# A change to a kernel

A Trainium2 kernel in Tile. Each change is traced through the code before it is run; then its result is given, and at the end why.

## The inputs

The reference program's inputs, by name, type and shape:

~~~text
x: float32 [4, 8, 512, 512]
L0_conv_Wq: float32 [512, 512]
L0_conv_bnq_g: float32 [512]
L0_conv_bnq_b: float32 [512]
L0_conv_bnq_m: float32 [512]
L0_conv_bnq_v: float32 [512]
L0_conv_Wk: float32 [512, 512]
L0_conv_bnk_g: float32 [512]
L0_conv_bnk_b: float32 [512]
L0_conv_bnk_m: float32 [512]
L0_conv_bnk_v: float32 [512]
L0_conv_Wv: float32 [512, 512]
L0_conv_bnv_g: float32 [512]
L0_conv_bnv_b: float32 [512]
L0_conv_bnv_m: float32 [512]
L0_conv_bnv_v: float32 [512]
L0_conv_Wp: float32 [512, 512]
L0_conv_bnp_g: float32 [512]
L0_conv_bnp_b: float32 [512]
L0_conv_bnp_m: float32 [512]
L0_conv_bnp_v: float32 [512]
L0_conv_bias_table: float32 [1023, 8]
L0_conv_gate_scale: float32 [512]
L0_conv_gate_shift: float32 [512]
L1_conv_w: float32 [8, 1, 13, 13]
L2_conv_weight: float32 [8, 8, 3, 3]
L2_conv_bias: float32 [8]
L3_conv_weight: float32 [8, 8, 3, 3]
L3_conv_bias: float32 [8]
~~~

## The kernel

This version passes the check below. Parts that the changes do not touch are left out, as marked.

~~~python
import math
from contextlib import ExitStack
import numpy as np
import concourse.bass as bass
import concourse.tile as tile
from concourse import bass_isa, mybir
from concourse._compat import with_exitstack
from concourse.masks import make_identity
F32 = mybir.dt.float32
BF16 = mybir.dt.bfloat16
F16 = mybir.dt.float16
F32R = mybir.dt.float32r
F8 = mybir.dt.float8e4
AF = mybir.ActivationFunctionType
ALU = mybir.AluOpType
AX = mybir.AxisListType
PSUM = bass.MemoryType.PSUM
P = 128
T, B, N, D, H = 4, 8, 512, 512, 8
DH = D // H
NC = N // P
SQ = 32
G = 4
PAIR = B // G
EPS = 1e-5
MAX_Q = 127.0
ROUND = 12582912.0
K1, R1 = 13, 6
PH, NV = 4, D // 4
W1_IN, W1_OUT = 28, 16
W1_N = N // W1_OUT
X1_R, X1_U = N + 2 * R1, (D + 2 * R1) // PH
SHIFTS = 4
# ... lines 34 to 36 left out
OCT, QUAD = 8, 4
HALF, QP = P // 2, P // 4
W2_N = N // W2_ROWS
N_PREP = W2_N // 2 + 1
N_3 = W2_N // 2 + 1
LAG = 2
RING = W2_N + 2 * LAG + 5
BN = [f"L0_conv_bn{n}_{s}" for n in "qkvp" for s in "gbmv"]
COLS = BN + ["L0_conv_gate_scale", "L0_conv_gate_shift"]
def shape_constants():
# ... lines 47 to 49 left out
    ind = (group[:, None] == np.arange(G)).astype(np.float32)
    same = (group[:, None] == group[None, :]).astype(np.float32)
    slide = np.zeros((K1, PH, W1_IN + W1_OUT - 1, PH), np.float32)
    for d in range(K1):
        slide[d, np.arange(PH), W1_OUT - 1 + d, np.arange(PH)] = 1
    eye = np.zeros((P // PH, PH, SHIFTS, W1_OUT, PH), np.float32)
    for o in range(W1_OUT):
        for f in range(PH):
            eye[o + R1, (f + R1) % PH, (f + R1) // PH, o, f] = 1
    inside = (p // B != OCT - 1).astype(np.float32)[:, None]
    c128 = np.concatenate([block, same, ind, inside, eye.reshape(P, -1)], 1)
    def rows(n, first_out, slots):
        into = np.zeros((3, B, 2, n, n, B), np.float32)
        for o in range(n):
            for k in range(2):
                for i, row in enumerate(slots):
                    dy = row + k * n - (o + first_out) + 1
                    if 0 <= dy < 3:
                        into[dy, np.arange(B), k, o, i, np.arange(B)] = 1
        return into.reshape(3 * B, -1)
    c24 = np.concatenate([rows(OCT, 0, [*range(OCT - 1), -1]), rows(QUAD, 1, range(QUAD))], 1)
    return c128, slide.reshape(K1, -1), c24
@with_exitstack
def network(ctx: ExitStack, tc: tile.TileContext, i: dict, out: bass.AP):
    nc = tc.nc
    x_in = i["x"]
    x1d = [[tc.dram_tile([X1_R, PH * X1_U], F32, name=f"x1_{t}_{b}") for b in range(B)] for t in range(T)]
    x2d = [tc.dram_tile([N * B, D], F32, name=f"x2_{t}") for t in range(T)]
    const = ctx.enter_context(tc.tile_pool(name="const", bufs=1))
    small = ctx.enter_context(tc.tile_pool(name="small", bufs=2))
    block = const.tile([P, P], F32, name="block")
    nc.gpsimd.dma_start(block, i["c128"][:, :P])
    ident = const.tile([P, P], F32, name="ident")
    make_identity(nc, ident)
    n_half = PAIR * N * 2
    avg = const.tile([P, P], F32, name="avg")
    nc.vector.memset(avg, 1.0 / n_half)
    avg_quarter = const.tile([P, P], F32, name="avg_quarter")
    nc.vector.memset(avg_quarter, 0.5 / n_half)
    neg_half = const.tile([P, 4 * G], F32, name="neg_half")
    nc.vector.memset(neg_half, -0.5)
    def group_steps(stats, n_groups, n, mask, weights, psum, name, n_each=D // 2, bufs=2, then=None):
        mean, m2 = stats[:, :, :, 1], stats[:, :, :, 2]
        gs = [P, n_groups]
        buf = small.tile([P, n_groups, n], F32, tag="gbuf", name=f"gbuf_{name}")
        part_sum = small.tile(gs, F32, tag="gsum", name=f"gsum_{name}")
        m = small.tile(gs, F32, tag=f"gmean_{bufs}", name=f"gmean_{name}", bufs=bufs)
        r = small.tile(gs, F32, tag=f"grstd_{bufs}", name=f"grstd_{name}", bufs=bufs)
        masks = mask.unsqueeze(1).to_broadcast([P, n_groups, n]) if mask is not None else None
        def over_partitions(src):
            nc.vector.tensor_reduce(part_sum, src, AX.X, ALU.add)
            yield
            ps = psum.tile(gs, F32, tag="misc", name=f"gps_{name}")
            nc.tensor.matmul(ps, lhsT=weights, rhs=part_sum, start=True, stop=True)
            yield
            return ps
        if mask is None:
            nc.vector.tensor_copy(m, (yield from over_partitions(mean)))
        else:
            nc.vector.tensor_mul(buf, mean, masks)
            nc.vector.tensor_copy(m, (yield from over_partitions(buf)))
        if then is not None:
            then(m)
        nc.vector.tensor_sub(buf, mean, m.unsqueeze(2).to_broadcast([P, n_groups, n]))
        nc.vector.tensor_mul(buf, buf, buf)
        nc.vector.scalar_tensor_tensor(
            buf, m2, 1.0 / n_each, buf, op0=ALU.mult, op1=ALU.add
        )
        if mask is not None:
            nc.vector.tensor_mul(buf, buf, masks)
        nc.vector.tensor_scalar_add(r, (yield from over_partitions(buf)), EPS)
        nc.gpsimd.tensor_tensor(r, r, neg_half[:, :n_groups], op=ALU.pow)
        return m, r
    def group_stats(*args, **kwargs):
        steps = group_steps(*args, **kwargs)
        while True:
            try:
                next(steps)
            except StopIteration as end:
                return end.value
    r1 = const.tile([P, G, T], F32, name="r1")
    mr1 = const.tile([P, G, T], F32, name="mr1")
    band1d = tc.dram_tile([K1_P, W1_OUT * B * SHIFTS * PH], F32, name="band1d")
    w_sum = const.tile([P, B], F32, name="w_sum")
    def norm1(g, psum):
        m, r = group_stats(
            st1[g].rearrange("p t b c k (h z) -> p t (b c k h) z", z=3), T, PAIR * NC * 4, None,
            avg_quarter, psum, f"x1_{g}", n_each=D // 4,
        )
        nc.vector.tensor_copy(r1[:, g, :], r)
        nc.vector.tensor_mul(mr1[:, g, :], m, r)
    first = ctx.enter_context(ExitStack())
    shared = first.enter_context(tc.tile_pool(name="shared", bufs=1))
    st1 = [shared.tile([P, T, PAIR, NC, 2, 6], F32, name=f"st1_{g}") for g in range(2)] * 2
    with ExitStack() as s:
        head = layer0(
            s, tc, i, x_in, x1d, ident, block, avg, group_stats, st1, norm1, band1d, r1, w_sum, shared
        )
    def pool(name, bufs=1, **where):
        return tc.tile_pool(name=name, bufs=bufs, reuse_waits="tile", **where)
    late = ctx.enter_context(pool("late", side="right"))
    c_late = late.tile([P, P + G + 1], F32, name="c_late")
    nc.gpsimd.dma_start(c_late, i["c128"][:, P : 2 * P + G + 1])
    avg_same, ind, inside = c_late[:, :P], c_late[:, P : P + G], c_late[:, P + G :]
    nc.vector.tensor_scalar_mul(avg_same, avg_same, 1.0 / n_half)
    m2 = late.tile([P, T, G], F32, name="m2")
    r2 = late.tile([P, T, G], F32, name="r2")
    most = late.tile([P, G], F32, name="most")
    early = {
        "x": ctx.enter_context(pool("x2", 7, side="right")),
        "y": ctx.enter_context(pool("y2", 2, side="right")),
        "o": ctx.enter_context(pool("o3", 6, side="right")),
    }
    with ExitStack() as s:
        ps_1 = s.enter_context(pool("ps_2", space=PSUM))
        st2 = s.enter_context(pool("st2")).tile(
            [P, T, B, W1_N // 2 // N_PS1, 6], F32, name="st2"
        )
        layer1 = Layer1(
            s, tc, x1d, x2d, avg, group_steps, r1, mr1, st2, m2, r2, most, w_sum, head, ps_1, pool
        )
        layer1.group(0)
# ... lines 172 to 187 left out
):
    nc = tc.nc
    half_scale = 0.5 / math.sqrt(D)
    ps_mm = s.enter_context(tc.tile_pool(name="ps_mm", bufs=7, space=PSUM))
    ps_1 = s.enter_context(tc.tile_pool(name="ps_1", bufs=1, space=PSUM))
    wpool = s.enter_context(tc.tile_pool(name="w0", bufs=1))
    n_x1 = W1_N * X1_U
    wv = shared.tile([P, NC * D], F32, tag="v", name="w_v")
    wkq = shared.tile([P, max(2 * NC * D, n_x1)], F32, tag="kq", name="w_kq")
# ... lines 197 to 200 left out
    eye = shared.tile([K1_P, SHIFTS, M1], F32, name="eye")
    c_twice = {n: wpool.tile([P, D], F32, name=f"c2_{n}") for n in "vkp"}
    toep = [wpool.tile([P, H, 3, N // 2 + P], BF16, name=f"toep_{j}") for j in range(3)]
    wpT = [wpool.tile([P, NC, D], F32R, name=f"wp_{j}") for j in range(2)]
    cols = wpool.tile([P, len(COLS), NC], F32, name="cols")
    a_half = wpool.tile([P, 4, NC], F32, name="a_half")
    c_half = wpool.tile([P, 4, NC], F32, name="c_half")
    xp = s.enter_context(tc.tile_pool(name="x0", bufs=4))
    xqp = s.enter_context(tc.tile_pool(name="xq0", bufs=1))
    small0 = s.enter_context(tc.tile_pool(name="s0", bufs=4))
    x1p = s.enter_context(tc.tile_pool(name="x1p", bufs=2))
    state = s.enter_context(tc.tile_pool(name="state", bufs=1))
    work = s.enter_context(tc.tile_pool(name="work", bufs=1))
    def load_weights(n, engine):
        rows = i[f"wT_{n}"].rearrange("(q c a) e -> q a c e", c=NC, a=SQ)
        for q in range(P // SQ):
            engine.dma_start(wT[n][q * SQ : (q + 1) * SQ], rows[q])
    nc.scalar.dma_start(cols.rearrange("p a b -> p (a b)"), i["cols"])
    bn = cols[:, :16, :].rearrange("p (n s) c -> p n s c", s=4)
    def batch_norms():
        neg_half = wpool.tile([P, 4, NC], F32, name="nh0")
# ... lines 222 to 234 left out
    def as_rows_of(cols, rows):
        n = cols.shape[1]
        ps = ps_mm.tile([n, P], F32, tag="mm", name="ps_rows")
        nc.tensor.transpose(ps, cols, ident)
        nc.scalar.copy(rows[:n], ps)
        return rows[:n]
    def rows_of():
        return work.tile([P, 2, P], F32, tag="kvb", name="rows", bufs=2)
    def along_free(rows, j):
        n = rows.shape[0]
        ps = ps_mm.tile([P, D], F32, tag="mm", name="ps_free")
        for c in range(NC):
            at = NC * j + c
            nc.tensor.matmul(
                ps[:, c * P : (c + 1) * P], lhsT=ident[:n, at : at + 1].to_broadcast([n, P]),
                rhs=rows, start=True, stop=True,
            )
        return ps
    def phases(x):
        return x.rearrange("p (v g) -> p g v", g=PH)
    def prepare_in(n):
        j = "qkvp".index(n)
        scale = along_free(a_rows, j)
        for k in range(NC):
            nc.vector.tensor_mul(wT[n][:, k, :], wT[n][:, k, :], scale)
        return nc.scalar.mul(c_twice[n], along_free(c_rows, j), 2.0).ins
    n_h, n_u = N - 1, toep[0].shape[3]
    def split_bias():
        parts = tc.dram_tile([3, H * 3 * n_h], BF16, name="bias_parts")
        src = state.tile([3 * H, 2, n_h], F32, tag="h_o", name="bias_table")
        own, same = src[:, 0, :], src[:, 1, :]
        nc.vector.memset(same, 0.0)
        def rows(first):
            return bass.AP(i["table"].tensor, first * N // 2, [[2 * N - 1, H], [1, n_h]])
        for x, first in enumerate((1, 2, 0)):
            cut = slice(x * H, (x + 1) * H)
            nc.scalar.dma_start(own[cut], rows(first))
            if x > 0:
                nc.scalar.dma_start(same[cut], rows(1))
        nc.vector.tensor_sub(own, own, same)
        nc.vector.tensor_scalar_mul(own, own, math.sqrt(D))
        part = state.tile([3 * H, 3, n_h], BF16, tag="h_p", name="bias_part")
        for z in range(3):
            nc.vector.tensor_copy(part[:, z, :], own)
            if z < 2:
                nc.vector.tensor_sub(own, own, part[:, z, :])
        for x in range(3):
            nc.scalar.dma_start(
                bass.AP(
                    parts.tensor, parts.offset + x * n_h,
                    [[3 * n_h, H], [H * 3 * n_h, 3], [1, n_h]],
                ),
                part[x * H : (x + 1) * H],
            )
        return parts
    def prepare_bias(parts):
        for h in range(0, H, 2):
            for z in range(3):
                hankel = state.tile(
                    [P, 6, n_u], BF16, tag="h_o" if (h + z) % 2 else "h_p", name="hankel"
                )
                nc.scalar.dma_start(
                    hankel,
                    bass.AP(
                        parts.tensor, parts.offset + (z * H + h) * 3 * n_h,
                        [[1, P], [n_h, 6], [1, n_u]],
                    ),
                )
                nc.scalar.copy(
                    toep[z][:, h : h + 2].rearrange("p h x u -> p (h x) u"), hankel[:, :, ::-1]
                )
    def prepare_out():
        gate_scale, gate_shift = cols[:, 16, :], cols[:, 17, :]
        scale_wp = work.tile([P, 2, D], F32, tag="so8", name="scale_wp")
        scale, wp = scale_wp[:, 0, :], scale_wp[:, 1, :]
        nc.scalar.copy(scale, along_free(a_rows, 3))
        shift = ps_1.tile([P, NC], F32, tag="misc", name="shift")
        for k in range(NC):
            wp32 = work.tile([P, D], F32, tag="so", name="wp32", bufs=2)
            nc.scalar.dma_start(wp32, i["wT_p"][k * P : (k + 1) * P, :])
            for e in range(NC):
                nc.tensor.matmul(
                    shift[:, e : e + 1],
                    lhsT=wp32[:, e * P : (e + 1) * P],
                    rhs=gate_shift[:, k : k + 1],
                    start=k == 0 and e == 0,
                    stop=k == NC - 1,
                    skip_group_check=True,
                )
            nc.vector.scalar_tensor_tensor(
                wp.rearrange("p (g v) -> p g v", g=PH), phases(wp32),
                gate_scale[:, k : k + 1], phases(scale), op0=ALU.mult, op1=ALU.mult,
            )
            nc.scalar.copy(wpT[0][:, k, :], wp)
            nc.vector.tensor_sub(wp, wp, wpT[0][:, k, :].bitcast(F32))
            nc.scalar.copy(wpT[1][:, k, :], wp)
        c = c_half[:, 3, :]
        nc.vector.tensor_sub(c, shift, bn[:, 3, 2, :])
        nc.vector.tensor_mul(c, c, a_half[:, 3, :])
        nc.vector.scalar_tensor_tensor(c, bn[:, 3, 1, :], 0.5, c, op0=ALU.mult, op1=ALU.add)
        rows = rows_of()[:, 0]
        nc.scalar.mul(
            c_twice["p"].rearrange("p (g v) -> p g v", g=PH),
            phases(along_free(as_rows_of(c, rows), 0)), 2.0,
        )
    def load_x(b, t, name):
        got = []
        for c in range(NC):
            xt = xp.tile([P, D], F32, tag="x", name=f"{name}_{b}_{t}_{c}")
            nc.sync.dma_start(xt, x_in[t, b, c * P : (c + 1) * P, :])
            got.append(xt)
        return got
    def load_quarters(b, t):
        xt = xqp.tile([P, N // SQ, P], F32, tag="xq", name=f"xq_{b}_{t}")
        rows = x_in[t, b].rearrange("(j s) (q f) -> q s j f", s=SQ, f=P)
        for q in range(P // SQ):
            nc.sync.dma_start(xt[q * SQ : (q + 1) * SQ], rows[q])
        return xt
    def as_rows(xt):
        flat = xt.rearrange("p j f -> p (j f)")
        return [flat[:, c * D : (c + 1) * D] for c in range(NC)]
    def count(xt, stats, pair):
        for c in range(NC):
            nc.vector.bn_stats(stats[:, pair, c, :], xt[c])
    def norm_of(g, t, stats):
        return group_stats(
            stats.rearrange("p b c (h z) -> p (b c h) z", z=3).unsqueeze(1), 1, PAIR * NC * 2,
            None, avg, ps_1, f"x0_{g}_{t}", bufs=2 * T + 1,
        )
    def new_stats(g, t):
        return small0.tile([P, PAIR, NC, 6], F32, tag="st0", name=f"st0_{g}_{t}")
    def neuron_o(ps, j, t, spikes):
        scale, most = half_scale * 2**t, float(2**t)
        h = h_of["o"][:, j, :]
        v = work.tile([P, N], F32, tag="v", name="v_o", bufs=2)
        if t == 0:
            nc.scalar.mul(v, ps, scale)
        else:
            nc.vector.scalar_tensor_tensor(v, ps, scale, h, op0=ALU.mult, op1=ALU.add)
        nc.vector.tensor_scalar(spikes, v, most, None, op0=ALU.is_ge, saturate=False)
        if t < T - 1:
            nc.vector.scalar_tensor_tensor(h, v, most, v, op0=ALU.is_lt, op1=ALU.mult)
    def neuron_q(ps, c, t, spikes):
        a_col, c_col = a_half[:, 0, c : c + 1], c_half[:, 0, c : c + 1]
        h = h_of["q"][:, c, :]
        v = work.tile([P, N], F32, tag="v", name="v_q", bufs=2)
        if t == 0:
            nc.vector.tensor_scalar(v, ps, a_col, c_col, op0=ALU.mult, op1=ALU.add)
        else:
            nc.vector.scalar_tensor_tensor(v, ps, a_col, h, op0=ALU.mult, op1=ALU.add)
        nc.vector.tensor_scalar(spikes, v, 1.0, None, op0=ALU.is_ge, saturate=False)
        if t < T - 1:
            nc.vector.scalar_tensor_tensor(v, v, 1.0, v, op0=ALU.is_lt, op1=ALU.mult)
            nc.scalar.activation(h, v, AF.Identity, bias=c_col, scale=0.5)
    def potential(ps, n, c, t):
        before = c_twice[n] if t == 0 else h_of[n][:, c, :]
        v = work.tile([P, D], F32, tag="v", name=f"v_{n}", bufs=2)
        op = nc.vector.scalar_tensor_tensor(v, before, 0.5, ps, op0=ALU.mult, op1=ALU.add)
        potentials.append(op.ins)
        return v
    def keep(v, n, c, t):
        if t < T - 1:
            h = h_of[n][:, c, :]
            nc.vector.scalar_tensor_tensor(h, v, 1.0, v, op0=ALU.is_lt, op1=ALU.mult)
            nc.gpsimd.tensor_add(h, h, c_twice[n])
    def transposed(xt, k):
        xk = work.tile([P, N], F32, tag="xn", name="xn", bufs=5)
        nc.vector.transpose(
            xk.rearrange("p (j s) -> p j s", s=SQ), xt[:, :, k * SQ : (k + 1) * SQ]
        )
        return xk
    def new_spikes():
        return {
            "q": work.tile([P, NC, 2, N], F8, tag="q", name="q"),
            "v": work.tile([P, NC, H, 2, DH], F8, tag="vtok", name="vtok"),
            "both": work.tile([P, 2, H, 2, DH], F8, tag="both", name="both"),
            "kvb": [],
        }
    def project_in(n, c, xn, got, t):
        ps = ps_mm.tile([P, D], F32, tag="mm", name="ps_in")
        cut = slice(c * P, (c + 1) * P)
        for k in range(NC):
            lhsT, rhs = (wT["q"][:, k, cut], xn[k]) if n == "q" else (xn[k][:, cut], wT[n][:, k, :])
            mm = nc.tensor.matmul(ps, lhsT=lhsT, rhs=rhs, start=k == 0, stop=k == NC - 1)
        if n == "q":
            neuron_q(ps, c, t, got["q"][:, c, t % 2, :])
        else:
            v = potential(ps, n, c, t)
            out, own = got["k"][:, c, :], v
            if n == "v":
                out, own = got["v"][:, c, :, t % 2, :], v.rearrange("p (h e) -> p h e", e=DH)
            nc.vector.tensor_scalar(out, own, 1.0, None, op0=ALU.is_ge, saturate=False)
            keep(v, n, c, t)
        return mm.ins
    def keys_values(got, t):
        k, v, two = got["k"], got["v"], t % 2
        nc.vector.tensor_tensor(
            got["both"][:, :, :, two, :], v[:, :2, :, two, :], v[:, 2:, :, two, :], op=ALU.add,
            saturate=False,
        )
        kv = ps_mm.tile([P, NC, P], F32, tag="mm", name="ps_kv")
        for j in range(NC):
            for c in range(NC):
                nc.tensor.matmul(
                    kv[:, j, :], lhsT=k[:, c, j * P : (j + 1) * P],
                    rhs=v[:, c, 2 * j : 2 * j + 2, two, :],
                    start=j == 0 and c == 0, stop=c == NC - 1, skip_group_check=True,
                )
        kvb = work.tile([P, NC, P], F16, tag="kvb", name="kvb", bufs=2)
        nc.vector.tensor_mul(kvb, kv, block.unsqueeze(1).to_broadcast([P, NC, P]))
        got["kvb"].append(kvb)
    def attend(got, t):
        q, v, both = got["q"], *(
            got[n].rearrange("p c h t e -> p c h (t e)") for n in ("v", "both")
        )
        spikes = work.tile([P, NC, 2, N], F8, tag="so8", name="so8")
        half = N // 2
        common, own = {}, {}
        def biased(out, src, h, x, start):
            for c in range(2):
                u = P * (1 - c)
                for z in range(3):
                    nc.tensor.matmul(
                        out, lhsT=src[:, c, h, :], rhs=toep[z][:, h, x, u : u + half],
                        start=start and c == 0 and z == 0, stop=c == 1 and z == 2,
                        skip_group_check=True,
                    )
        def shared_part(j):
            common[j] = ps_mm.tile([P, 2, half], F32, tag="mm", name="ps_x")
            for two in range(2):
                biased(common[j][:, two, :], both, 2 * j + two, 0, two == 0)
        def own_part(h):
            own[h] = ps = ps_mm.tile([P, 2, half], F32, tag="mm", name="ps_own")
            nc.scalar.copy(
                ps, common[h // 2][:, h % 2, :].unsqueeze(1).to_broadcast([P, 2, half])
            )
            biased(ps[:, 0, :], v[:, 2:], h, 1, False)
            biased(ps[:, 1, :], v[:, :2], h, 2, False)
        def finish(j):
            ps = [ps_mm.tile([P, N], F32, tag="mm", name=f"ps_f{a}") for a in range(2)]
            for two in range(2):
                rows = own[2 * j + two].rearrange("p a n -> p (a n)")
                for a in range(2):
                    nc.scalar.copy(
                        ps[a][two * DH : (two + 1) * DH, :], rows[a * DH : (a + 1) * DH, :]
                    )
            for a in range(2):
                nc.tensor.matmul(
                    ps[a], lhsT=got["kvb"][a][:, j, :], rhs=q[:, j, a, :], start=False, stop=True,
                    skip_group_check=True,
                )
                neuron_o(ps[a], j, t + a, spikes[:, j, a, :])
        shared_part(0)
        own_part(0)
        for j in range(NC):
            if j + 1 < NC:
                shared_part(j + 1)
            own_part(2 * j + 1)
            if j + 1 < NC:
                own_part(2 * j + 2)
            finish(j)
        return spikes
    def project_out(so, c, xt, b, t):
        dst = x1d[t][b]
        last = D + 2 * R1 - 1
        ps = ps_mm.tile([P, D], F32, tag="mm", name="ps_out")
        tokens = work.tile([P, NC, P], F32R, tag="so", name="so", bufs=2)
        nc.scalar.copy(tokens, so[:, :, t % 2, c * P : (c + 1) * P])
        for k in range(NC):
            for z in range(2):
                nc.tensor.matmul(
                    ps, lhsT=tokens[:, k, :], rhs=wpT[z][:, k, :],
                    start=k == 0 and z == 0, stop=k == NC - 1 and z == 1,
                )
        v = potential(ps, "p", c, t)
        x1 = x1p.tile([P, PH, X1_U], F32, tag="x1", name=f"x1s_{b}_{t}_{c}")
        by_phase = xt.rearrange("p (v g) -> p g v", g=PH)
        for z in range(2):
            f, u = (2 * z + R1) % PH, (2 * z + R1) // PH
            own = x1[:, f : f + 2, u : u + NV]
            two = slice(2 * z, 2 * z + 2)
            nc.vector.scalar_tensor_tensor(
                own, v.rearrange("p (g v) -> p g v", g=PH)[:, two, :], 1.0,
                by_phase[:, two, :], op0=ALU.is_ge, op1=ALU.add,
            )
            nc.vector.bn_stats(st1[b // PAIR][:, t, b % PAIR, c, z, :], own)
        keep(v, "p", c, t)
        for f in range(PH):
            right = D + R1 + (f - R1 - D) % PH
            for first, end, mirror in ((f, R1, 2 * R1), (right, last + 1, 2 * (last - R1))):
                n = len(range(first, end, PH))
                u, fm, um = first // PH, (mirror - first) % PH, (mirror - first) // PH
                nc.gpsimd.tensor_copy(
                    x1[:, f, u : u + n], x1[:, fm, um - n + 1 : um + 1][:, ::-1]
                )
        flat = x1.rearrange("p f u -> p (f u)")
        at = R1 + c * P
        nc.gpsimd.dma_start(dst[at : at + P, :], flat)
        for n in range(R1):
            if c == 0:
                nc.scalar.dma_start(dst[n : n + 1, :], flat[R1 - n : R1 - n + 1, :])
            if c == NC - 1:
                row = P - 1 - R1 + n
                nc.scalar.dma_start(dst[X1_R - 1 - n : X1_R - n, :], flat[row : row + 1, :])
    steps = [(b, t) for b in range(B) for t in range(T)]
    last = len(steps) - 1
    norms, xs, xns = {}, {}, {}
    potentials = []
    def statistics(g, t, pair, xt):
        key = g, t
        if pair == 0:
            norms[key] = new_stats(g, t)
        count(xt, norms[key], pair)
        if pair == PAIR - 1:
            norms[key] = norm_of(g, t, norms[key])
    def transpose(n, k):
        if n <= last:
            b, t = steps[n]
            if k == 0:
                m, r = norms[b // PAIR, t]
                flat = xs[n].rearrange("p j f -> p (j f)")
                nc.vector.tensor_scalar(flat, flat, m, r, op0=ALU.subtract, op1=ALU.mult)
            xns.setdefault(n, []).append(transposed(xs[n], k))
            if k == NC - 1:
                del xs[n]
    def load(n):
        if n <= last:
            xs[n] = load_quarters(*steps[n])
    def next_group(n):
        g, j = divmod(n + 1, PAIR * T)
        if g + 1 < G:
            t, pair = divmod(j, PAIR)
            statistics(g + 1, t, pair, load_x((g + 1) * PAIR + pair, t, "xs"))
    def start_layer1():
        band = shared.tile([K1_P, W1_OUT, B, SHIFTS, PH], F32, tag="v", name="band1")
        nc.sync.dma_start(band.rearrange("p r c s o -> p (r c s o)"), band1d)
        x = shared.tile([K1_P, W1_N, X1_U], F32, tag="kq", name="x1_0_0")
        load_image(nc, x, x1d[0][0])
        bt = shared.tile([K1_P, SHIFTS, M1], F32, name="bt_0_0")
        image_bands(nc, bt, band, 0, r1[:, 0, 0:1], eye)
        return band, eye, x, bt
    normed = batch_norms()
    rows = rows_of()
    a_rows = as_rows_of(a_half.rearrange("p n c -> p (n c)"), rows[:, 0])
    c_rows = as_rows_of(c_half[:, :3, :].rearrange("p n c -> p (n c)"), rows[:, 1])
    with tc.issue_after(normed):
        load(0)
        statistics(0, 0, 0, as_rows(xs[0]))
        statistics(0, 0, 1, load_x(1, 0, "xs"))
        for n in "vkq":
            load_weights(n, nc.sync)
        bias_parts = split_bias()
    for k in range(NC):
        transpose(0, k)
    prepare_in("v")
    first = []
    h_of = {n: state.tile([P, NC, N], F32, tag=f"h_{n}", name=f"h_{n}") for n in "vkq"}
    for n in range(last + 3):
        done = n - 2
        if done >= 0:
            b, t = steps[done]
            if done % 2 == 0:
                with tc.issue_after(did) if done == 0 else ExitStack():
                    so = attend(spikes, t)
            residual = load_x(b, t, "xr")
            if done == last - 1:
                head = start_layer1()
        if n <= last:
            if n % 2 == 0:
                spikes = new_spikes()
            spikes["k"] = work.tile([P, NC, D], F8, tag="k", name="k")
            g, j = divmod(n, PAIR * T)
            if n > 0:
                load(n + 1)
            if j == 2 and g > 0:
                norm1(g - 1, ps_1)
            if g == 0 and 0 < n < T - 1:
                statistics(0, n + 1, 0, as_rows(xs[n + 1]))
                statistics(0, n + 1, 1, load_x(1, n + 1, "xs"))
            if n > 0:
                next_group(n - 1)
        for a, name in enumerate("vkq"):
            for c in range(NC):
                if n <= last:
                    did = project_in(name, c, xns[n], spikes, steps[n][1])
                if (n, name, c) == (0, "v", 0):
                    first += [prepare_in("k"), did, potentials[0]]
                    with ExitStack() as behind:
                        for op in first:
                            behind.enter_context(tc.issue_after(op))
                        load(1)
                        statistics(0, 1, 0, as_rows(xs[1]))
                        statistics(0, 1, 1, load_x(1, 1, "xs"))
                if done >= 0 and a < 2 and c % 2:
                    project_out(so, 2 * a + c // 2, residual[2 * a + c // 2], b, t)
                if a == 2 and c % 2:
                    transpose(n + 1, c // 2)
            if name == "k" and n <= last:
                keys_values(spikes, steps[n][1])
        if n <= last:
            del xns[n]
        for k in range(2, NC):
            transpose(n + 1, k)
        if n == 0:
            with ExitStack() as behind:
                for op in first:
                    behind.enter_context(tc.issue_after(op))
                prepare_bias(bias_parts)
                prepare_out()
                next_group(-1)
                bands1(tc, i, band1d, w_sum, eye, ps_mm, state)
            for name in "op":
                h_of[name] = state.tile([P, NC, N], F32, tag=f"h_{name}", name=f"h_{name}")
    return head
def bands1(tc, i, band1d, w_sum, eye, psum, state):
    nc = tc.nc
    n_s = SHIFTS * PH
    n_w, n_p = K1 + 2 * (PH - 1), K1 * PH
    scratch = state.tile([P, 2 * P + B * n_w + PH * n_p + B], F32, tag="h_p", name="bands1")
    at = 0
    def part(n_part, n):
        nonlocal at
        at += n
        return scratch[:n_part, at - n : at]
    zeros, band = part(K1_P, P), part(n_p, P)
    w1 = part(K1, B * n_w).rearrange("k (c d) -> k c d", c=B)
    c13 = part(K1, PH * n_p).rearrange("k (f j) -> k f j", f=PH)
    rows = part(K1, B)
    nc.scalar.dma_start(
        c13, i["c13"].rearrange("k (f j) -> k f j", f=PH)[:, :, (W1_OUT - 1) * PH :][:, :, :n_p]
    )
    nc.vector.memset(w1, 0.0)
    taps = w1[:, :, PH - 1 : PH - 1 + K1]
    nc.scalar.dma_start(taps, i["w1"].rearrange("k (c d) -> k c d", c=B))
    nc.scalar.dma_start(
        eye.rearrange("p s m -> p (s m)"), i["c128"][:K1_P, i["c128"].shape[1] - SHIFTS * M1 :]
    )
    nc.vector.memset(zeros, 0.0)
    rest = band1d.rearrange("p (r m) -> p r m", r=W1_OUT)
    nc.scalar.dma_start(rest, zeros.unsqueeze(1).to_broadcast([K1_P, W1_OUT, P]))
    ps = psum.tile([n_p, P], F32, tag="mm", name="ps_band")
    for f in range(PH):
        nc.tensor.matmul(
            ps, lhsT=c13[:, f, :], rhs=w1[:, :, f : f + n_s], start=f == 0, stop=f == PH - 1
        )
    nc.vector.tensor_copy(
        band.rearrange("p (m o) -> p m o", o=PH), ps.rearrange("p (m o) -> p m o", o=PH)[:, :, ::-1]
    )
    row = W1_OUT * P
    nc.scalar.dma_start(
        bass.AP(band1d.tensor, band1d.offset, [[row, n_p], [PH * row + P, W1_OUT], [1, P]]),
        band.unsqueeze(1).to_broadcast([n_p, W1_OUT, P]),
    )
    nc.vector.tensor_reduce(rows, w1, AX.X, ALU.add)
    nc.vector.memset(zeros[:K1, :], 1.0)
    ps = psum.tile([P, B], F32, tag="mm", name="ps_sum")
    nc.tensor.matmul(ps, lhsT=zeros[:K1, :], rhs=rows, start=True, stop=True)
    nc.vector.tensor_copy(w_sum, ps)
def load_image(nc, xt, src):
    row, n_half = PH * X1_U, W1_N // 2
    for w0 in (0, n_half):
        nc.sync.dma_start(
            xt[:, w0 : w0 + n_half, :],
            bass.AP(
                src.tensor, src.offset + w0 * W1_OUT * row,
                [[X1_U, K1_P], [W1_OUT * row, n_half], [1, X1_U]],
            ),
        )
def image_bands(nc, bt, band, b, r, eye):
    for z in range(SHIFTS):
        split = [x.rearrange("p (r o) -> p r o", o=PH) for x in (bt[:, z, :], eye[:, z, :])]
        nc.vector.scalar_tensor_tensor(
            split[0], band[:, :, b, z, :], r[:K1_P], split[1], op0=ALU.mult, op1=ALU.add
        )
class Layer1:
# ... lines 710 to 719 left out
        self.xp = s.enter_context(pool("x1", 3))
# ... lines 721 to 723 left out
    def image(self, g, b, t, off):
        nc = self.nc
        n_half = W1_N // 2
# ... lines 727 to 729 left out
        else:
            xt = self.xp.tile([K1_P, W1_N, X1_U], F32, tag="x", name=f"x1_{b}_{t}")
            load_image(nc, xt, self.x1d[t][b])
            bt = self.bp.tile([K1_P, SHIFTS, M1], F32, tag="bt", name=f"bt_{b}_{t}")
            image_bands(nc, bt, self.band, b, self.r1[:, g, t : t + 1], self.eye)
        xo = self.op.tile([P, n_half // N_PS1, N_PS1 * NV], F32, tag="xo", name=f"xo1_{b}_{t}")
        for a in range(n_half // N_PS1):
            ps = self.ps_c.tile([P, N_PS1 * NV], F32, tag="conv", name="ps_conv1")
# ... lines 738 to 758 left out
        dst = self.x2d[t]
# ... lines 760 to 769 left out
    def group(self, g):
        nc = self.nc
        n_a = W1_N // 2 // N_PS1
        self.ends[g] = [
            self.bp.tile([P, T, PAIR, n_a], F32, tag=name, name=f"{name}_{g}") for name in ("hi", "lo")
        ]
        for b in range(g * PAIR, (g + 1) * PAIR):
            off = self.bp.tile([P, T], F32, tag="off", name=f"off_{b}")
# ... lines 778 to 787 left out
        steps = self.group_steps(
            self.st2[:, :, g * PAIR : (g + 1) * PAIR].rearrange(
                "p t b k (h z) -> p t (b k h) z", z=3
            ),
            T, PAIR * n_a * 2, None, self.avg, self.ps_1, f"x2_{g}",
        )
# ... lines 794 to 811 left out
def weights23(tc, i, pool, early, ps_1, ident, inside):
    nc = tc.nc
    def col(name, n=1):
        return pool.tile([P, n], F32, name=name)
# ... lines 816 to 818 left out
    into = early["x"].tile([P, 2, D], F32, tag="x", name="into2")
    into2 = into.rearrange("p n d -> p (n d)")[:n_taps, :n2]
    nc.scalar.dma_start(into2, i["c24"][:, :n2])
    parts = early["y"].tile([P, 2, D], F32, tag="y", name="parts")
# ... lines 823 to 833 left out
    def banded(into, taps, n, band, name):
        size, n_c = n * B, taps.shape[1]
        for k in range(2):
            ps = ps_1.tile([P, n, n_c], F32, tag="misc", name=f"ps_{name}")
# ... lines 838 to 849 left out
    band3 = pool.tile([P, 2, 4, QP], F32, name="band3")
    banded(into3, w3, QUAD, band3, "band3")
    w["band3"] = band3[:, :, :3, :]
    w["sum3"] = pool.tile([P, 2, QP], F32, name="sum3")
# ... lines 854 to 856 left out
    wall = early["y"].tile([P, 2, D], F32, tag="y", name="wall")
# ... lines 858 to 866 left out
    w["band2"] = band2 = pool.tile([P, 3, 3, HALF], BF16, name="band2")
    banded(into2, w2, OCT, band2, "band2")
    nc.vector.tensor_scalar_mul(band2[:, 2], band2[:, 0], inside)
    w["xq"] = [pool.tile([P, 2, PH + 2, NV], BF16, name=f"xq_{j}") for j in range(3)]
    for xq in w["xq"]:
        nc.gpsimd.memset(xq, 0.0)
    w["st3"] = [pool.tile([P, W2_N, 6], F32, name=f"st3_{j}") for j in range(2)]
    w["sums"] = [pool.tile([P, 2, W2_N], F32, name=f"sums_{j}") for j in range(2)]
# ... lines 875 to 880 left out
):
# ... lines 882 to 886 left out
    one = wpool.tile([P, 1], F32, name="most_1")
    nc.vector.tensor_reduce(one, most, AX.X, ALU.max)
    ps = ps_1.tile([1, P], F32, tag="misc", name="ps_most")
    nc.tensor.transpose(ps, one, ident)
    top = wpool.tile([1, 1], F32, name="top")
# ... lines 892 to 894 left out
    ones = wpool.tile([1, P], F32, name="ones_1")
    nc.vector.memset(ones, 1.0)
    ps = ps_1.tile([P, 1], F32, tag="misc", name="ps_top")
    nc.tensor.matmul(ps, lhsT=ones, rhs=top, start=True, stop=True)
    sx = wpool.tile([P, 1], F32, name="sx")
# ... lines 900 to 902 left out
    for mine, src in ((w["m"], m2), (w["r"], r2)):
        own = wpool.tile([P, T, G], F32, tag="own", name="own")
# ... lines 905 to 910 left out
    x3 = s.enter_context(pool("x3")).tile([P, RING, PH + 2, NV], F32, name="x3")
    free, slots, edged = list(range(RING)), {}, set()
    ahead, ready = {}, {}
    def rows_of(t, row, n, n_p):
        src = x2d[t]
        return bass.AP(
            src.tensor, src.offset + row * B * D, [[D, n_p], [W2_ROWS * B * D, n], [1, D]]
        )
    def load(t, p):
        ahead[t, p] = xt = early["x"].tile([P, 2, D], F32, tag="x", name=f"x2_{t}_{p}")
        first = 2 * p * W2_ROWS
# ... lines 922 to 936 left out
    def part_of(p):
        return (slice(QP, HALF), slice(0, 1)) if p == N_PREP - 1 else (slice(0, P), slice(0, 2))
    def tiles_apart(t, p):
        tiles = part_of(p)[1]
        return [slice(j, j + 1) for j in range(2)] if (t, p) == (0, 0) else [tiles]
    def normalise(t, p):
        own = part_of(p)[0]
        x = ahead.pop((t, p))
        y = early["y"].tile([P, 2, D], F32, tag="y", name="y2")
# ... lines 946 to 962 left out
        xq = w["xq"][(t * N_PREP + p) % 3]
# ... lines 964 to 974 left out
    def per(t):
        return 4 if t == 0 else 2
    def token(weights, at):
        ps = ps_1.tile([P, 1], F32, tag="misc", name="token")
        own = weights[at:, :]
        nc.tensor.matmul(
            ps[: P - at, :], lhsT=own, rhs=own[:, :1], start=True, stop=True,
            tile_position=(at, 0),
        )
    def products2(ps, t, k, dx, last):
        halves = [slice(a * HALF, (a + 1) * HALF) for a in range(2)]
        for a, half in enumerate(halves):
# ... lines 987 to 999 left out
    def layer2(t, p):
        for k in (2 * p, 2 * p + 1) if p < N_PREP - 1 else (W2_N,):
            if k < W2_N:
                open2[k] = ps_2.tile([P, D], F32, tag="conv2", name="ps_conv2")
# ... lines 1004 to 1017 left out
    def evict2(t, k, ps):
        x = ready[t, k // 2][0][:, k % 2, :]
        slots[t, k] = free.pop(0)
# ... lines 1021 to 1029 left out
        if summed:
            square = wpool.tile([P, D], BF16, tag="square", name="square")
# ... lines 1032 to 1039 left out
    def norm3(t):
# ... lines 1041 to 1045 left out
        stats = st3.rearrange("p (a n) z -> p a n z", n=n)[:, :, 1:, :]
# ... lines 1047 to 1058 left out
        zero = wpool.tile([P, 1], F32, tag="zero", name="zero")
        pad = wpool.tile([P, PH + 2, NV], F32, tag="pad", name="pad")
        band = wpool.tile([P, 2, 3, QP], F32, tag="band", name="band_t")
        const = wpool.tile([P, 1], F32, tag="const", name="const")
        def padding(m):
            nc.vector.tensor_sub(zero, m, w["b2"])
            nc.gpsimd.tensor_copy(
                pad.rearrange("p g v -> p (g v)"), zero.to_broadcast([P, (PH + 2) * NV])
            )
        norms[t] = zero, band, const, pad
# ... lines 1069 to 1073 left out
        scaled = wpool.tile([P, 1], F32, tag="scaled", name="scaled")
# ... lines 1075 to 1077 left out
        ps = ps_1.tile([P, 1], F32, tag="misc", name="ps_const")
# ... lines 1079 to 1087 left out
    def banks3(i):
        got, first_low = [], QUAD * (N_3 - 2) + 2
        if i < N_3 - 1:
            first = QUAD * (i - 1) + 2
            got.append([(q, c) for c, q in enumerate(range(first, first + QUAD)) if q >= -1])
        k = N_3 - 2 + i
        got.append([(QUAD * k + c, c) for c in range(QUAD) if QUAD * k + c >= first_low])
        return got
    def quad_of(t, q):
        k, g = divmod(q, QUAD)
        if 0 <= k < W2_N:
            return x3[g * QP : (g + 1) * QP, slots[t, k]], g
        return norms[t][3][g * QP : (g + 1) * QP], g
    def edge(t, i):
        zero = norms[t][0]
        for quads in banks3(i):
            for q, _ in quads:
                for k in (q // QUAD, (q + 1) // QUAD):
                    if 0 <= k < W2_N and (t, k) not in edged:
                        edged.add((t, k))
                        flat = x3[:, slots[t, k]].rearrange("p g v -> p (g v)")
                        n = (PH + 2) * NV
                        nc.gpsimd.tensor_copy(flat[:, 0 : n : n - 1], zero.to_broadcast([P, 2]))
    def products3(banks, n, dx, last):
        t, i = divmod(n, N_3)
        band = norms[t][1]
# ... lines 1114 to 1125 left out
    def layer3(n):
        t, i = divmod(n, N_3)
        if n < T * N_3:
# ... lines 1129 to 1131 left out
            open3[n] = [
                space.tile([P, D], F32, tag=tag, name=f"ps_{tag}") for _ in banks3(i)
# ... lines 1134 to 1144 left out
    def evict3(t, i, banks):
        const = norms[t][2]
        for ps, quads in zip(banks, banks3(i)):
            o = early["o"].tile([P, D], F32, tag="o", name="o3")
# ... lines 1149 to 1168 left out
        free.extend(slots.pop((t, k)) for k in done_with)
    n_all = T * N_PREP
    norms, norm = {}, iter(())
# ... lines 1172 to 1193 left out
def kernel(**inputs):
# ... lines 1195 to 1199 left out
    arrays = {
# ... lines 1201 to 1207 left out
        "b2": np.tile(a["L2_conv_bias"], W2_ROWS)[:, None],
        "b3": np.tile(a["L3_conv_bias"], W2_ROWS)[:, None],
# ... lines 1210 to 1215 left out
    aps = {
        k: nc.dram_tensor(f"in_{k}", v.shape, F32, kind="ExternalInput").ap()
        for k, v in arrays.items()
    }
    out = nc.dram_tensor("out_0", (T, B, N, D), F32, kind="ExternalOutput").ap()
    with tile.TileContext(nc) as tc:
        network(tc, aps, out)
    got = run_bass_kernel_spmd(nc, [{f"in_{k}": v for k, v in arrays.items()}], core_ids=[0])
    return got.results[0]["out_0"]
~~~

## The check

Each version is built for the chip and then run in the instruction-level simulator with its race detector on. The run must end, and the outputs must be finite and agree with the reference within bounds. A version can fail by a data race, a semaphore race, a deadlock, NaN or inf, wrong values, a read of memory that it has not written, or a refusal by the build. The simulator fills memory that was never written with NaN and refuses most reads of bytes that still belong to an earlier tile. Tile gives a tile its slot at its first write; tiles of one tag take their slots in the order in which the code first writes them, while other ready work may be reordered; a deadlock over slots is found when the kernel is built.

## Change 1, to the kernel above

~~~diff
--- before.py
+++ after.py
@@ -84,20 +84,22 @@
     n_half = PAIR * N * 2
     avg = const.tile([P, P], F32, name="avg")
     nc.vector.memset(avg, 1.0 / n_half)
-    avg_quarter = const.tile([P, P], F32, name="avg_quarter")
-    nc.vector.memset(avg_quarter, 0.5 / n_half)
     neg_half = const.tile([P, 4 * G], F32, name="neg_half")
     nc.vector.memset(neg_half, -0.5)
-    def group_steps(stats, n_groups, n, mask, weights, psum, name, n_each=D // 2, bufs=2, then=None):
+    def group_steps(
+        stats, n_groups, n, mask, weights, psum, name, n_each=D // 2, bufs=2, then=None, share=None
+    ):
         mean, m2 = stats[:, :, :, 1], stats[:, :, :, 2]
         gs = [P, n_groups]
-        buf = small.tile([P, n_groups, n], F32, tag="gbuf", name=f"gbuf_{name}")
+        buf = small.tile([P, n_groups, n], F32, tag="gbuf", name=f"gbuf_{name}", bufs=1)
         part_sum = small.tile(gs, F32, tag="gsum", name=f"gsum_{name}")
         m = small.tile(gs, F32, tag=f"gmean_{bufs}", name=f"gmean_{name}", bufs=bufs)
         r = small.tile(gs, F32, tag=f"grstd_{bufs}", name=f"grstd_{name}", bufs=bufs)
         masks = mask.unsqueeze(1).to_broadcast([P, n_groups, n]) if mask is not None else None
         def over_partitions(src):
             nc.vector.tensor_reduce(part_sum, src, AX.X, ALU.add)
+            if share is not None:
+                nc.vector.tensor_scalar_mul(part_sum, part_sum, share)
             yield
             ps = psum.tile(gs, F32, tag="misc", name=f"gps_{name}")
             nc.tensor.matmul(ps, lhsT=weights, rhs=part_sum, start=True, stop=True)
@@ -134,7 +136,7 @@
     def norm1(g, psum):
         m, r = group_stats(
             st1[g].rearrange("p t b c k (h z) -> p t (b c k h) z", z=3), T, PAIR * NC * 4, None,
-            avg_quarter, psum, f"x1_{g}", n_each=D // 4,
+            avg, psum, f"x1_{g}", n_each=D // 4, share=0.5,
         )
         nc.vector.tensor_copy(r1[:, g, :], r)
         nc.vector.tensor_mul(mr1[:, g, :], m, r)
@@ -303,15 +305,22 @@
                 nc.scalar.copy(
                     toep[z][:, h : h + 2].rearrange("p h x u -> p (h x) u"), hankel[:, :, ::-1]
                 )
-    def prepare_out():
+    def load_out(pool, tag, first, n):
+        rows = []
+        for k in range(first, first + n):
+            rows.append(pool.tile([P, D], F32, tag=tag, name=f"wp32_{k}"))
+            nc.scalar.dma_start(rows[-1], i["wT_p"][k * P : (k + 1) * P, :])
+        return rows
+    def prepare_out(wp_rows):
         gate_scale, gate_shift = cols[:, 16, :], cols[:, 17, :]
         scale_wp = work.tile([P, 2, D], F32, tag="so8", name="scale_wp")
         scale, wp = scale_wp[:, 0, :], scale_wp[:, 1, :]
         nc.scalar.copy(scale, along_free(a_rows, 3))
         shift = ps_1.tile([P, NC], F32, tag="misc", name="shift")
         for k in range(NC):
-            wp32 = work.tile([P, D], F32, tag="so", name="wp32", bufs=2)
-            nc.scalar.dma_start(wp32, i["wT_p"][k * P : (k + 1) * P, :])
+            if k == NC - 1:
+                wp_rows += load_out(x1p, "x1", k, 1)
+            wp32 = wp_rows[k]
             for e in range(NC):
                 nc.tensor.matmul(
                     shift[:, e : e + 1],
@@ -382,7 +391,7 @@
             nc.vector.tensor_scalar(v, ps, a_col, c_col, op0=ALU.mult, op1=ALU.add)
         else:
             nc.vector.scalar_tensor_tensor(v, ps, a_col, h, op0=ALU.mult, op1=ALU.add)
-        nc.vector.tensor_scalar(spikes, v, 1.0, None, op0=ALU.is_ge, saturate=False)
+        nc.vector.tensor_scalar(spikes, v, 1.0, None, op0=ALU.is_ge)
         if t < T - 1:
             nc.vector.scalar_tensor_tensor(v, v, 1.0, v, op0=ALU.is_lt, op1=ALU.mult)
             nc.scalar.activation(h, v, AF.Identity, bias=c_col, scale=0.5)
@@ -405,7 +414,7 @@
         return xk
     def new_spikes():
         return {
-            "q": work.tile([P, NC, 2, N], F8, tag="q", name="q"),
+            "q": work.tile([P, NC, 2, N], F16, tag="q", name="q"),
             "v": work.tile([P, NC, H, 2, DH], F8, tag="vtok", name="vtok"),
             "both": work.tile([P, 2, H, 2, DH], F8, tag="both", name="both"),
             "kvb": [],
@@ -426,12 +435,14 @@
             nc.vector.tensor_scalar(out, own, 1.0, None, op0=ALU.is_ge, saturate=False)
             keep(v, n, c, t)
         return mm.ins
-    def keys_values(got, t):
-        k, v, two = got["k"], got["v"], t % 2
+    def add_halves(got, t):
+        v, two = got["v"], t % 2
         nc.vector.tensor_tensor(
             got["both"][:, :, :, two, :], v[:, :2, :, two, :], v[:, 2:, :, two, :], op=ALU.add,
             saturate=False,
         )
+    def keys_values(got, t):
+        k, v, two = got["k"], got["v"], t % 2
         kv = ps_mm.tile([P, NC, P], F32, tag="mm", name="ps_kv")
         for j in range(NC):
             for c in range(NC):
@@ -485,6 +496,7 @@
                 )
                 neuron_o(ps[a], j, t + a, spikes[:, j, a, :])
         shared_part(0)
+        keys_values(got, t + 1)
         own_part(0)
         for j in range(NC):
             if j + 1 < NC:
@@ -498,7 +510,8 @@
         dst = x1d[t][b]
         last = D + 2 * R1 - 1
         ps = ps_mm.tile([P, D], F32, tag="mm", name="ps_out")
-        tokens = work.tile([P, NC, P], F32R, tag="so", name="so", bufs=2)
+        tag, n_bufs = ("xn", 5) if b == B - 1 and t >= T - 2 else ("so", 1)
+        tokens = work.tile([P, NC, P], F32R, tag=tag, name="so", bufs=n_bufs)
         nc.scalar.copy(tokens, so[:, :, t % 2, c * P : (c + 1) * P])
         for k in range(NC):
             for z in range(2):
@@ -532,21 +545,24 @@
         nc.gpsimd.dma_start(dst[at : at + P, :], flat)
         for n in range(R1):
             if c == 0:
-                nc.scalar.dma_start(dst[n : n + 1, :], flat[R1 - n : R1 - n + 1, :])
+                nc.gpsimd.dma_start(dst[n : n + 1, :], flat[R1 - n : R1 - n + 1, :])
             if c == NC - 1:
                 row = P - 1 - R1 + n
-                nc.scalar.dma_start(dst[X1_R - 1 - n : X1_R - n, :], flat[row : row + 1, :])
+                nc.gpsimd.dma_start(dst[X1_R - 1 - n : X1_R - n, :], flat[row : row + 1, :])
     steps = [(b, t) for b in range(B) for t in range(T)]
     last = len(steps) - 1
-    norms, xs, xns = {}, {}, {}
+    norms, xs, xns, due = {}, {}, {}, []
     potentials = []
-    def statistics(g, t, pair, xt):
+    def statistics(g, t, pair, xt, later=False):
         key = g, t
         if pair == 0:
             norms[key] = new_stats(g, t)
         count(xt, norms[key], pair)
         if pair == PAIR - 1:
-            norms[key] = norm_of(g, t, norms[key])
+            if later:
+                due.append(key)
+            else:
+                norms[key] = norm_of(g, t, norms[key])
     def transpose(n, k):
         if n <= last:
             b, t = steps[n]
@@ -564,7 +580,7 @@
         g, j = divmod(n + 1, PAIR * T)
         if g + 1 < G:
             t, pair = divmod(j, PAIR)
-            statistics(g + 1, t, pair, load_x((g + 1) * PAIR + pair, t, "xs"))
+            statistics(g + 1, t, pair, load_x((g + 1) * PAIR + pair, t, "xs"), later=True)
     def start_layer1():
         band = shared.tile([K1_P, W1_OUT, B, SHIFTS, PH], F32, tag="v", name="band1")
         nc.sync.dma_start(band.rearrange("p r c s o -> p (r c s o)"), band1d)
@@ -583,7 +599,6 @@
         statistics(0, 0, 1, load_x(1, 0, "xs"))
         for n in "vkq":
             load_weights(n, nc.sync)
-        bias_parts = split_bias()
     for k in range(NC):
         transpose(0, k)
     prepare_in("v")
@@ -611,6 +626,9 @@
             if g == 0 and 0 < n < T - 1:
                 statistics(0, n + 1, 0, as_rows(xs[n + 1]))
                 statistics(0, n + 1, 1, load_x(1, n + 1, "xs"))
+            while due:
+                g, t_due = due.pop()
+                norms[g, t_due] = norm_of(g, t_due, norms[g, t_due])
             if n > 0:
                 next_group(n - 1)
         for a, name in enumerate("vkq"):
@@ -629,8 +647,10 @@
                     project_out(so, 2 * a + c // 2, residual[2 * a + c // 2], b, t)
                 if a == 2 and c % 2:
                     transpose(n + 1, c // 2)
+                if (a, c) == (2, 2) and n <= last and n % 2 == 0:
+                    keys_values(spikes, steps[n][1])
             if name == "k" and n <= last:
-                keys_values(spikes, steps[n][1])
+                add_halves(spikes, steps[n][1])
         if n <= last:
             del xns[n]
         for k in range(2, NC):
@@ -639,10 +659,12 @@
             with ExitStack() as behind:
                 for op in first:
                     behind.enter_context(tc.issue_after(op))
-                prepare_bias(bias_parts)
-                prepare_out()
+                wp_rows = load_out(x1p, "x1", 0, 2) + load_out(work, "so", 2, 1)
+                prepare_bias(split_bias())
                 next_group(-1)
-                bands1(tc, i, band1d, w_sum, eye, ps_mm, state)
+        if n == 1:
+            prepare_out(wp_rows)
+            bands1(tc, i, band1d, w_sum, eye, ps_mm, state)
             for name in "op":
                 h_of[name] = state.tile([P, NC, N], F32, tag=f"h_{name}", name=f"h_{name}")
     return head
~~~

### Trace

1. Hunks, in order.
- `avg_quarter` (const, 512 B) goes; `gbuf` gets `bufs=1`; `share` adds a multiply of `part_sum`.
- `norm1` uses `avg` with `share=0.5`.
- `load_out` is new. `prepare_out(wp_rows)` takes rows from tags `x1` and `so` and loads row 3 into `x1`.
- `neuron_q` drops `saturate=False`; tile `q` becomes F16.
- `keys_values` splits: `add_halves` stays after "k". The product runs at `(a, c) == (2, 2)` for even n and inside `attend` for odd n.
- `tokens` takes `so` with 1 buffer, or `xn` with 5 at the end.
- Edge-row stores move from the scalar to the gpsimd queue.
- `statistics` may defer `norm_of` through `due`.
- `split_bias` moves to the end of n = 0; `prepare_out`, `bands1` and the `h_of` "op" tiles move to n = 1.

2. Scaling. `avg` is 1/n_half and `share` is 0.5, so each `over_partitions` in `norm1` yields 0.5/n_half times the sum, as the removed weights did. The multiply is VectorE in SBUF on `part_sum`, already written by `tensor_reduce`. It is a same-engine read after write, which Tile orders with its own semaphores. The second pass rewrites `part_sum` after the first matmul read it, a dependency Tile tracks.

3. `gbuf` with one slot. Can two generators hold it at once? With `mask is None`, the first write is `nc.vector.tensor_sub(buf, mean, ...)`, after the first two yields. The last read is the `tensor_reduce` before the next yield, so the tile is never live across a yield. All printed calls pass None. A masked call would be live across yields; the `norm3` call is left out and carries no verdict.

4. Space in layer 0, bytes per partition, rounded to 32.
- const: block, ident, avg 1536, neg_half 64, r1 and mr1 128, w_sum 32: 1760.
- small: gbuf 512, gsum, gmean_2 and grstd_2 192, nine-deep mean and rstd 576: 1280.
- shared: st1 2×1536, v 8192, kq 32×131×4 = 16768, eye 1024, bt 1024: 30080.
- w0: c2 6144, toep 3×18432, wp 16384, cols 288, a_half, c_half and nh0 192: 78304.
- x0 8192, xq0 8192, s0 768, x1p 2×2112 = 4224, state 5×8192 = 40960.
- work: v 4096, kvb 2048, so8 4096, so 2048, xn 10240, q 8192, vtok 4096, both 2048, k 2048: 38912.
Total 212672. The Trainium skill's SBUF page leaves about 208 KiB, 212992, usable after the DMA scratch. The margin is at most 320 B. The previous total was 1024 B lower (+4096 q, −2048 so, −512 avg_quarter, −512 gbuf). Unseen small tiles in `batch_norms` could use part of that margin; the visible sum fits.

5. `q` in F16. The writer is `tensor_scalar(spikes, v, 1.0, None, op0=ALU.is_ge)`, giving 0 or 1, exact in F16. The reader is the matmul with `lhsT=got["kvb"][a]`, also F16, so both operands now share a dtype. The output stays F32 in PSUM.

6. Who writes `kvb`, and from which `k`? At n = 0, (2,2): `k` and `v[..., 0, :]` of step 0 are complete after a = 1, and kvb0 is appended. At n = 1 the new `k` tile (one slot) is first written at a = 1, after the read of the old one. At n = 2 `attend(spikes, 0)` runs before `spikes = new_spikes()` and before the new `spikes["k"]`. So `keys_values(got, 1)` reads step 1's `k` and half 1 of `v`, and kvb1 is appended before the first `finish`. Middle trip: n = 16 runs attend for steps 14 and 15 with t = 2, so t + 1 = 3 and two = 1. Last: n = 32 has done = 30 and t + 1 = 3, and `k` of n = 31 is still current. List order is even then odd, as `got["kvb"][a]` needs.

7. Slots of `kvb` (2). The first writes are rows, kvb0, the `rows` of `prepare_out` at n = 1, then kvb1 at n = 2. The third needs the first released. `a_rows` is last read by `along_free(a_rows, 3)` at the top of `prepare_out`, before `as_rows_of(c, rows)` writes. `c_rows` was read by `prepare_in` at v and k. kvb1 takes the slot after the second rows tile. The kvb of n = 2 waits for kvb0, last read by the attend before it in code. No cycle.

8. PSUM. `ps_kv` sits between `ps_x` and the first `ps_own`, in seven `mm` slots, and is freed by `tensor_mul`. Its start flag is on j = 0, c = 0 only. The other columns find their bits cleared and overwrite, as the Trainium skill's PSUM page describes for disjoint columns. No other group opens in that bank.

9. `wp_rows`. Tiles 0 and 1 fill both `x1` slots and tile 2 fills the one `so` slot, all at the end of n = 0. Does row 3 wait for ever? It needs tile 0 released, whose last readers are the shift matmuls and `scalar_tensor_tensor` at k = 0. Both precede `if k == NC - 1`. The first `x1s` and `tokens` come at n = 2, after `prepare_out`. The `so8` tile `scale_wp` likewise precedes the first spikes tile. `shift` holds the only `misc` bank, and nothing inside `prepare_out` asks for another.

10. `state` tags. `h_o`: bias_table, odd hankels, then h_o. `h_p`: bias_part, even hankels, bands1, then h_p. Each earlier tile's reads come before the next in code. `h_of["o"]` and `h_of["p"]` are created at the end of n = 1, and `attend` first touches one at n = 2. `toep`, `wpT` and `c_twice["p"]` are all written before n = 2.

11. `tokens` on `xn`. The branch is taken for b = 7, t = 2 or 3, thus n = 32 and 33. `transpose` is guarded by `n <= last`, and the four `xn` tiles of step 31 were last read at n = 31. Size is 2048 B in both. With one `so` slot elsewhere, each tokens tile is released by its own matmuls before the next copy, so that only serialises.

12. `due`. At n = 1 `next_group(0)` gives pair 1 of (1, 0); its norm runs at n = 2, and it is needed by `transpose(8, 0)` at n = 7. The tightest kind is (1, 3): counted at n = 7, normed at n = 8, needed at n = 10. The last is (3, 3): due at n = 23, normed at n = 24, used at n = 26. The loop rebinds `g`, but both tests on `g` come earlier and `g, j` is recomputed each trip. The `st0` tag has four slots, and at most two tiles wait.

13. Edge stores. Source rows of `flat` and DRAM destinations are unchanged and F32 to F32, so gpsimd is legal. Rows 0–5 and the last six are disjoint from `dst[at : at + P]`. Completion order between DMAs is not assumed; `load_image` reads the DRAM tile through Tile's dependencies.

14. Weighing. No printed line gives an unwritten read, a slot cycle or a changed value. The tightest place is the margin of step 4, at most 320 B, with some unseen tiles; a build refusal for space is the main residual risk, and a masked `gbuf` the second. The riskiest new access is the late read of step 1's `k` in `attend`, closed by `attend` standing before `spikes["k"] = work.tile(...)`. The forecast is a pass.

Verdict before the run: it passes the check (chance of passing: 82 in 100).

### Result

The version passed the check.

## Why change 1 passed

A near version deadlocked:

~~~text
DeadlockException: Deadlock detected!
Tile xs_2_0_0_522 (needed by I-523, InstDMACopy from kernel.py::351) is waiting for a slot of tag 'x' of pool 'x0' (bufs=4); all of that tag's slots are held by wp32_0_459, wp32_1_461, wp32_2_463, wp32_3_465.
Tile xq_0_3_1050 (needed by I-1051, InstDMACopy from kernel.py::358) is waiting for a slot of tag 'xq' of pool 'xq0' (bufs=1); all of that tag's slots are held by xq_0_2_536.
If the tiles on a line above must be live at the same time, raise bufs= for their tag or give some of them another tag.
  line 1242, in kernel: with tile.TileContext(nc) as tc:
~~~

From that version to this one:

~~~diff
--- before.py
+++ after.py
@@ -306,9 +306,9 @@
                     toep[z][:, h : h + 2].rearrange("p h x u -> p (h x) u"), hankel[:, :, ::-1]
                 )
-    def load_out():
+    def load_out(pool, tag, first, n):
         rows = []
-        for k in range(NC):
-            rows.append(xp.tile([P, D], F32, tag="x", name=f"wp32_{k}"))
-            nc.scalar.dma_start(rows[k], i["wT_p"][k * P : (k + 1) * P, :])
+        for k in range(first, first + n):
+            rows.append(pool.tile([P, D], F32, tag=tag, name=f"wp32_{k}"))
+            nc.scalar.dma_start(rows[-1], i["wT_p"][k * P : (k + 1) * P, :])
         return rows
     def prepare_out(wp_rows):
@@ -319,4 +319,6 @@
         shift = ps_1.tile([P, NC], F32, tag="misc", name="shift")
         for k in range(NC):
+            if k == NC - 1:
+                wp_rows += load_out(x1p, "x1", k, 1)
             wp32 = wp_rows[k]
             for e in range(NC):
@@ -542,11 +544,10 @@
         at = R1 + c * P
         nc.gpsimd.dma_start(dst[at : at + P, :], flat)
-        row = PH * X1_U
-        if c == 0:
-            mirror = bass.AP(dst.tensor, dst.offset + (R1 - 1) * row, [[-row, R1], [1, row]])
-            nc.gpsimd.dma_start(mirror, flat[1 : R1 + 1, :])
-        if c == NC - 1:
-            mirror = bass.AP(dst.tensor, dst.offset + (X1_R - 1) * row, [[-row, R1], [1, row]])
-            nc.gpsimd.dma_start(mirror, flat[P - 1 - R1 : P - 1, :])
+        for n in range(R1):
+            if c == 0:
+                nc.gpsimd.dma_start(dst[n : n + 1, :], flat[R1 - n : R1 - n + 1, :])
+            if c == NC - 1:
+                row = P - 1 - R1 + n
+                nc.gpsimd.dma_start(dst[X1_R - 1 - n : X1_R - n, :], flat[row : row + 1, :])
     steps = [(b, t) for b in range(B) for t in range(T)]
     last = len(steps) - 1
@@ -659,5 +660,5 @@
                 for op in first:
                     behind.enter_context(tc.issue_after(op))
-                wp_rows = load_out()
+                wp_rows = load_out(x1p, "x1", 0, 2) + load_out(work, "so", 2, 1)
                 prepare_bias(split_bias())
                 next_group(-1)
~~~

The weak place is holding preloaded `wp32` tiles (four in the near version, three in this one) from the end of n = 0 until `prepare_out` reads them at n = 1. The near version put all four in tag `x`, which has four slots. Its message shows `xs_2_0_0_522`, the load of `next_group(-1)`, waiting behind exactly those tiles.

The likely rest of the cycle, from the code: the `load_x(1, 2, "xs")` tiles at n = 1 queue behind it in tag `x`. `norm_of(0, 2, ...)` needs their counts. Its `gps` tile uses tag `misc` of `ps_1` (one buffer) and is written in code before `shift`. The matmuls of `prepare_out` that would free `wp32` need `shift`. `transpose(2, 0)` needs the same norm, so `xq_0_2_536` stays held, as the second line of the message says.

This version uses `load_out(x1p, "x1", 0, 2) + load_out(work, "so", 2, 1)`. No other tile of `x1` or `so` is first written before n = 2. Row 3 is requested only at `if k == NC - 1`, after the k = 0 readers of row 0. The statistics loads therefore keep all of tag `x`.

The deciding rule comes from the stated build check and the message: slots of a tag go out in code order of first writes, and a cycle is found at build.

On a chip. No chip run of this version is shown, and a pass in the simulator leaves that open.

The trace in hindsight. Step 9 decided it: it finds that `x1` and `so` get no other tile before `prepare_out` and that row 0's last readers precede the request for row 3. It does not follow the statistics loads in tag `x`, where the near version failed. The 212672 B recount correctly, and the margin is at most 320 B. The pass settles step 4's doubt about unseen small tiles, which rested on left-out `batch_norms` lines, and step 3's doubt about a masked call in `norm3`, as far as the check goes.

To carry over. When preloaded tiles are held across a loop trip, list every tile of the same tag first written before their last reader, and check whether that reader needs anything those tiles feed, including through a one-slot PSUM tag.
